# A change to a kernel

A Trainium2 kernel in raw Bass. Each change is traced through the code before it is run; then its result is given, and at the end why.

## The inputs

From the reference program:

~~~python
kernel_name = 'mk_gnn_ffn_d1_gnn_r32_bd2e38'
~~~

The reference program's inputs, by name, type and shape:

~~~text
x: float32 [3125, 256]
src: int32 [53125]
dst: int32 [53125]
L0_gnn_w: float32 [1]
L0_gnn_W1: float32 [64, 256]
L0_gnn_W2: float32 [32, 64]
L0_gnn_W3: float32 [256, 32]
L0_ffn_gamma: float32 [256]
L0_ffn_beta: float32 [256]
L0_ffn_Wr: float32 [256, 8]
L0_ffn_br: float32 [8]
L0_ffn_W1: float32 [8, 256, 512]
L0_ffn_b1: float32 [8, 512]
L0_ffn_W2: float32 [8, 512, 256]
L0_ffn_b2: float32 [8, 256]
~~~

## The kernel

This version passes the check below. Parts that the changes do not touch are left out, as marked.

~~~python
from contextlib import ExitStack
import concourse.bass as bass
from concourse import mybir
from concourse.alu_op_type import AluOpType as ALU
F32 = mybir.dt.float32
BF16 = mybir.dt.bfloat16
F16 = mybir.dt.float16
I32 = mybir.dt.int32
ACT = mybir.ActivationFunctionType
AX = mybir.AxisListType
P = 128
N = 3125
E = 53125
D = 256
T = 125
NT = N // T
G = 5
NG = NT // G
# ... lines 19 to 25 left out
WC2 = WC + 1
WB = 8
NBUF = 3
# ... lines 29 to 34 stand in the diff
MIN_QUADS = -(-(-(-2 * N // P)) // 4)
MAX_QUADS = NB // 4
EPS = 1e-5
# ... lines 38 to 41 left out
def build(nc, x, src, dst, gnn_w, gW1, gW2, gW3, gamma, beta, Wr, br, W1, b1, W2, b2, out):
    ctx = ExitStack()
    with ctx:
        def sb(name, shape, dt, where=ctx):
            return where.enter_context(nc.sbuf_tensor(name, shape, dt))
        def sem(name):
            return ctx.enter_context(nc.semaphore(name))
# ... lines 49 to 56 stand in the diff
        iota = sb("iota", [P, P], F32)
        count_up = sb("count_up", [P, P], BF16)
        part = sb("part", [P, 1], F32)
# ... lines 60 to 67 left out
        gW1T = sb("gW1T", [P, KD, F1], F32)
        gW2T = sb("gW2T", [F1, F2], F32)
        gW3T = sb("gW3T", [P, D], F32)
        h2T = sb("h2T", [P, G, T], F32)
        wr_sb = sb("wr_sb", [P, KD, NX], F32)
        wr_gam = sb("wr_gam", [P, KD, NX], F32)
        br_sb = sb("br_sb", [T, NX], F32)
        br_bet = sb("br_bet", [T, NX], F32)
        gamT = sb("gamT", [P, KD], F32)
        betT = sb("betT", [P, KD], F32)
        w_sb = sb("w_sb", [P, 1], F32)
# ... lines 79 to 87 stand in the diff
        rounds_f = sb("rounds_f", [1, 4], F32)
        rounds_i = sb("rounds_i", [1, 1], I32)
        psum = ctx.enter_context(nc.psum_tensor("psum", [P, 8, 512], F32))
        acc = psum[:, 0:4, :].rearrange("p b c -> p (b c)")
        L = {n: sem("load_" + n) for n in ("dst", "src", "nextrow", "small", "few", "experts")}
        x_in = [sem(f"load_x{g}") for g in range(NG)]
        c_pool, c_dve, c_pe = sem("const_pool"), sem("const_dve"), sem("const_pe")
        c_act, c_more = sem("const_act"), sem("const_more")
        link_dve, link_round, link_late = sem("link_dve"), sem("link_round"), sem("link_late")
        hi_got, kl_ready, kl_stored = sem("hi_got"), sem("kl_ready"), sem("kl_stored")
        crossing, rows_psum, rows_used = sem("crossing"), sem("rows_psum"), sem("rows_used")
        unsorted_dve, unsorted_pe = sem("unsorted_dve"), sem("unsorted_pe")
        start_dve, start_pe, size_dve, size_pe = sem("start_dve"), sem("start_pe"), sem("size_dve"), sem("size_pe")
        idx_ready, got_key = sem("idx_ready"), sem("got_key")
        rounds_ready = sem("rounds_ready")
        gW1_centred, var_ready, std_ready, rstd_ready = sem("gW1_centred"), sem("var_ready"), sem("std_ready"), sem("rstd_ready")
        xT_psum, xT_sb, z_psum, z_sb = sem("xT_psum"), sem("xT_sb"), sem("z_psum"), sem("z_sb")
        res_sum, zhi, zrest, zmid, zsplit = sem("res_sum"), sem("zhi"), sem("zrest"), sem("zmid"), sem("zsplit")
        keyT_psum, keyT_sb = sem("keyT_psum"), sem("keyT_sb")
        onehots, win_psum, win_sb = sem("onehots"), sem("win_psum"), sem("win_sb")
        at_in, applied, cts_pad = [[sem(f"at_in{i}_{k}") for k in range(2)] for i in range(NBUF)], sem("applied"), sem("cts_pad")
        y_ready, yT_psum, yT_sb = sem("y_ready"), sem("yT_psum"), sem("yT_sb")
# ... lines 110 to 129 stand in the diff
        gath = sb("gath", [T, NG, CH, 2], F32, early)
        keyT = sb("keyT", [P, 2, NW, 2], BF16, early)
        stats = sb("stats", [T, NT, 6], F32, early)
# ... lines 133 to 136 left out
        xT = sb("xT", [P, 2, 3, 2 * KD * T], F32, early)
        zres = sb("zres", [T, NT, F1], F32, early)
        z3 = sb("z3", [T, NT, 3, F1], BF16, early)
        gW1_sb = sb("gW1_sb", [F1, D], F32, early)
# ... lines 141 to 169 left out
        lt = ExitStack()
        w1_sb = sb("w1_sb", [P, NX, KD, H], F32, lt)
        w2_sb = sb("w2_sb", [P, NX, KH, D], F32, lt)
        b2_sb = sb("b2_sb", [P, NX, D], F32, lt)
        gidx = sb("gidx", [P, NB], I32, lt)
# ... lines 175 to 181 stand in the diff
        stats2 = sb("stats2", [T, NT, 6], F32, mlp)
        mv2 = sb("mv2", [T, NT, 2], F32, mlp)
        std_2 = sb("std_2", [T, NT], F32, mlp)
        rstd2 = sb("rstd2", [T, NT], F32, mlp)
        shift2 = sb("shift2", [T, NT], F32, mlp)
        tokT = sb("tokT", [P, KD, G, T], F32, mlp)
        mlp.close()
        route = ExitStack()
        rt = [sb(f"rt{i}", [T, NT, NX], F32, route) for i in range(4)]
        mask = sb("mask", [T, 2, NT, NX], F32, route)
        sel = sb("sel", [T, NT, NX], BF16, route)
        tot = sb("tot", [P, NX, NT], F32, route)
        blk = sb("blk", [P, 4, NX], F32, route)
        pos = sb("pos", [T, 2, NT], F32, route)
        pblk = sb("pblk", [T, 2, NT], F32, route)
        pblk16 = sb("pblk16", [T, 2, NT, 2], BF16, route)
        plane16 = sb("plane16", [T, 2, NT, 2], BF16, route)
        tile16 = sb("tile16", [T, NT, 2], BF16, route)
        pairno16 = sb("pairno16", [T, 2, NT, 2], BF16, route)
        oh_lane = sb("oh_lane", [T, 2, NT, P], BF16, route)
        oh_blk = sb("oh_blk", [T, 2, NT, NB], BF16, route)
# ... lines 203 to 218 stand in the diff
        lt.close()
        def chain(eng, s):
            st = {"base": 0, "n": 0}
            def done(ins):
                st["n"] += 1
                ins.then_inc(s, 1)
            def settle():
                eng.wait_ge(s, st["base"] + st["n"])
            def start(base):
                st["base"], st["n"] = base, 0
            return done, settle, start, st
        def spread(eng, to, from_, s):
            for p0, p1 in ((0, 112), (112, T)):
                eng.dma_start(to[p0:p1], from_[p0:p1]).then_inc(s, 16)
# ... lines 233 to 238 left out
        H3 = (6, 7, 0)
        TURN = (1, 2)
        ALL_BUT_LAST = NT - G
        halves = ((0, 3), (3, 5))
        SET = 5
        def at_count(r, i, par, half=1):
            return at_in[par][half], (r * FILLED[par] + i + 1) * 16
# ... lines 246 to 259 stand in the diff
                for par in range(NBUF):
                    body(NBUF * i + NBUF + par, i + 1, par)
            body(NT - 1, (NT - 1) // NBUF, (NT - 1) % NBUF)
        def middle_quads(eng):
            return eng.value_load(quads_i[0:1, 0:1], min_val=MIN_QUADS - 3, max_val=MAX_QUADS - 3)
        def all_blocks(eng, middle, body):
            for b in range(8):
                body(b, b % 4, b // 4, False)
            with eng.Fori(2, middle + 2) as i:
# ... lines 269 to 272 left out
        def static(b):
            return isinstance(b, int)
        @block.sync
        def _(sp):
# ... lines 277 to 290 left out
            sp.dma_start(w_sb[:], gnn_w.rearrange("(a b) -> a b", a=1).broadcast_to([P, 1])).then_inc(L["few"], 16)
            for to, from_ in ((gamT, gamma), (betT, beta)):
                sp.dma_start(to[:], from_.rearrange("(k p) -> p k", p=P), allow_slow_non_contiguous=True).then_inc(L["few"], 16)
            sp.dma_start(br_sb[:], br.rearrange("(a d) -> a d", a=1).broadcast_to([T, NX])).then_inc(L["few"], 16)
# ... lines 295 to 310 left out
            sp.nop(nofuse=True)
            sp.wait_ge(y_ready, 1)
            sp.dma_start(w1_sb[:].rearrange("p e k h -> p (e k) h"),
                         W1.rearrange("e (k p) h -> p (e k) h", p=P)).then_inc(L["experts"], 16)
            sp.dma_start(w2_sb[:].rearrange("p e k h -> p (e k) h"),
# ... lines 316 to 335 stand in the diff
                      allow_small_or_imprecise_dtypes=True).then_inc(c_pool, 1)
            pool.iota(part[:], pattern=[[0, 1]], base=0, channel_multiplier=1,
                      allow_small_or_imprecise_dtypes=True).then_inc(c_pool, 1)
            pool.iota(key_thr[:], pattern=[[NT * WD, NW]], base=-NT * HALF_RANGE, channel_multiplier=0,
                      allow_small_or_imprecise_dtypes=True).then_inc(c_pool, 1)
            pool.iota(dst_thr[:], pattern=[[T * WD, NG]], base=-HALF_RANGE, channel_multiplier=WD,
                      allow_small_or_imprecise_dtypes=True).then_inc(c_pool, 1)
# ... lines 343 to 348 left out
            pool.memset(pad[:], NO_EDGE).then_inc(c_pool, 1)
            pool.memset(start_f[:, NG:NG + 1], float(E)).then_inc(c_pool, 1)
            pool.memset(gW3T[:], 0.0).then_inc(c_more, 1)
# ... lines 352 to 357 stand in the diff
                      allow_small_or_imprecise_dtypes=True).then_inc(c_more, 1)
            pool.iota(count_up[:], pattern=[[1, P]], base=0, channel_multiplier=0,
                      allow_small_or_imprecise_dtypes=True).then_inc(c_more, 1)
            def gather_edges():
                for g in range(NG):
                    pool.indirect_dma_start(out=gath[:, g, :, :].rearrange("p c k -> p (c k)"), out_offset=None,
                                            in_=kl_dram,
                                            in_offset=bass.IndirectOffsetOnAxis(ap=start_i[:, g:g + 1], axis=0)
# ... lines 366 to 371 left out
            with pool.Fori(0, n_rounds) as r:
# ... lines 373 to 375 left out
                pool.nop(nofuse=True)
                gather_edges()
            def gather_column(b, j):
                pool.tensor_copy(gcol[:, j:j + 1], gidx[:, ds(b, 1)]).then_inc(gcol_ready, 1)
            def scatter_column(b, j, i):
                if not (static(b) and b < 4):
                    pool.wait_ge(scattered[j], 16 * i)
                pool.tensor_copy(scol[:, j:j + 1], sidx[:, ds(b, 1)]).then_inc(scol_ready, 1)
            def gather_block(b, j):
                pool.wait_ge(gcol_ready, b + 1)
                pool.nop(nofuse=True)
# ... lines 387 to 419 stand in the diff
        def _(act):
            for g in (0, 2, 4):
                load_x(act, g)
            act.wait_ge(c_pool, 12)
            act.wait_ge(L["src"], 32)
            act.activation(hi_f[:], edge_i[:, 1, :], ACT.Identity, bias=hi_bias[0:T, 0:1], scale=1.0 / T).then_inc(hi_got, 1)
            for k in (1, 2):
                act.wait_ge(hi_got, k)
                act.activation(hi_f[:], hi_f[:], ACT.Identity, bias=hi_bias[0:T, k:k + 1]).then_inc(hi_got, 1)
# ... lines 429 to 431 left out
            act.wait_ge(c_more, 2)
            act.copy(gW3T[0:F2, :], psum[0:F2, 7, 160:160 + D]).then_inc(c_act, 1)
# ... lines 434 to 441 left out
            def deviation(g):
                act.wait_ge(var_ready, g + 1)
                act.activation(std[:, g * G:(g + 1) * G], mv[:, g * G:(g + 1) * G, 1], ACT.Sqrt,
                               bias=eps[0:T, :]).then_inc(std_ready, 1)
# ... lines 446 to 492 left out
            def relu_y(g):
                for h, (t0, t1) in enumerate(halves):
                    act.wait_ge(yT_psum, g * 2 + h + 1)
                    act.activation(y1T[:, t0:t1, :].rearrange("p t n -> p (t n)"), psum[0:F1, 4 + h, 0:(t1 - t0) * T],
                                   ACT.Relu).then_inc(yT_sb, 1)
            def relu_h2(g):
                for h, (t0, t1) in enumerate(halves):
                    act.wait_ge(h2_psum, g * 2 + h + 1)
                    act.activation(h2T[0:F2, t0:t1, :].rearrange("p t n -> p (t n)"), psum[0:F2, 4 + h, 0:(t1 - t0) * T],
                                   ACT.Relu).then_inc(h2_sb, 1)
            def deviation2(g):
                act.wait_ge(tok_var, g + 1)
                act.activation(std_2[:, g * G:(g + 1) * G], mv2[:, g * G:(g + 1) * G, 1], ACT.Sqrt,
                               bias=eps2[0:T, :], scale=1.0 + EPS).then_inc(tok_std, 1)
# ... lines 507 to 513 stand in the diff
                    act.wait_ge(tokT_psum, g * G + t + 1)
                    act.copy(tokT[:, :, t, :], psum[:, TURN[(g * G + t) % len(TURN)], 0:KD * T].rearrange(
                        "p (k n) -> p k n", k=KD)).then_inc(tokT_sb, 1)
            act.wait_ge(L["few"], 80)
            for k in range(KD):
# ... lines 519 to 522 left out
            for k in range(NG + 1):
# ... lines 524 to 529 left out
                    relu_h2(k + 1)
                if k >= 1:
# ... lines 532 to 539 stand in the diff
                e = act.value_load(ebi[0:1, ds(b, 1)], min_val=0, max_val=NX - 1)
                if not (static(b) and b < 2):
                    act.wait_ge(up_psum, b - 1)
                act.copy(w1_now[:, j % 2, :, :].rearrange("p k h -> p (k h)"),
                         w1_sb[:, ds(e, 1), :, :].rearrange("p a k h -> p (a k h)")).then_inc(w1_copied, 1)
            copy_w1(0, 0)
            def block(b, j, i, last):
# ... lines 547 to 549 left out
                if not (static(b) and b < 2):
                    act.wait_ge(down_psum, b - 1)
# ... lines 552 to 561 stand in the diff
            pe.wait_ge(gW1_centred, 1)
            pe.wait_ge(L["small"], 64)
            for k in range(KD):
                pe.transpose(psum[:, 7, k * F1:(k + 1) * F1], gW1_sb[:, k * P:(k + 1) * P], ident[0:F1, 0:F1])
            pe.transpose(psum[0:F1, 7, 2 * F1:2 * F1 + F2], gW2_sb[:], ident[0:F2, 0:F2])
            for k in range(KD):
# ... lines 568 to 614 left out
            first_layer(3)
            turn_x_rows(4)
# ... lines 617 to 623 stand in the diff
                pe.matmul(psum[:, 5, :], ones16[0:1, :], zeros16[:], start=True, stop=True).then_inc(s_, 1)
            pe.wait_ge(zsplit, NG)
            n_rounds = pe.value_load(rounds_i[0:1, 0:1], min_val=1, max_val=MAX_ROUNDS)
# ... lines 627 to 682 left out
            def third_layer(g):
                for i in range(len(H3)):
                    if g >= 1:
                        pe.wait_ge(h3_used, (g - 1) * len(H3) + i + 1)
# ... lines 687 to 713 left out
            for k in range(NG + 2):
# ... lines 715 to 718 left out
                if k == 0:
                    pe.wait_ge(y_ready, NG)
                    pe.wait_ge(wr_ready, 1)
                    for i in range(KD):
                        last = pe.matmul(psum[0:T, 3, P - NX:P], betT[:, i:i + 1].broadcast_to([P, T]), wr_sb[:, i, :],
                                         start=(i == 0), stop=(i == KD - 1))
                    last.then_inc(bias_psum, 1)
                if k < NG:
                    third_layer(k)
                if k + 1 < NG:
# ... lines 729 to 735 stand in the diff
            pe.matmul(psum[:, 6, 0:2 * NB], ones16[0:1, :], zeros16[:, 0:2 * NB], start=True, stop=True)
            for k in range(2):
                pe.wait_ge(pair_oh, k + 1)
                for t in range(NT):
                    last = pe.matmul(psum[:, 6, 0:2 * NB].rearrange("p (v b) -> p v b", v=2), oh_lane[:, k, t, :],
# ... lines 741 to 743 left out
            pe.wait_ge(slots_ready, 1)
            def turn_x(b, j, i):
# ... lines 746 to 750 left out
                last.then_inc(xgT_psum, 1)
            def up_mm(b, j):
# ... lines 753 to 756 left out
                for c in range(KH):
                    for k in range(KD):
                        last = pe.matmul(psum[:, j % 2, c * P:(c + 1) * P],
                                         w1_now[:, j % 2, k, c * P:(c + 1) * P],
                                         xgT[:, j % 2, k, :], start=(k == 0), stop=(k == KD - 1))
                last.then_inc(up_psum, 1)
            def down_mm(b, j):
                e = pe.value_load(ebi[0:1, ds(b, 1)], min_val=0, max_val=NX - 1)
                pe.wait_ge(gelu_sb, b + 1)
                if not (static(b) and b < 2):
                    pe.wait_ge(down_sb, b - 1)
                for k in range(KH):
# ... lines 769 to 774 stand in the diff
                    turn_x(b + 1, (j + 1) % 4, i if j < 3 else i + 1)
                up_mm(b, j)
                if not (static(b) and b < 1):
                    down_mm(b - 1, (j - 1) % 4)
            middle = middle_quads(pe)
            all_blocks(pe, middle, expert_step)
            down_mm(4 * (middle + 2) + 3, 3)
        @block.vector
        def _(dve):
            done, settle, start, st = chain(dve, link_dve)
            def floor_of(out, in_, add, scale):
                done(dve.tensor_scalar(out, in_, add, scale, ALU.add, ALU.mult))
                settle()
                done(dve.tensor_scalar(out, out, 0.5, MAGIC, ALU.subtract, ALU.add))
                settle()
                done(dve.tensor_scalar(out, out, MAGIC, None, ALU.subtract))
                settle()
            dve.wait_ge(c_pool, 2)
            dve.tensor_scalar(ident[:], iota[:], part[:], None, ALU.is_equal).then_inc(c_dve, 1)
            dve.tensor_scalar(later[:], iota[:], part[:], None, ALU.is_gt).then_inc(c_dve, 1)
# ... lines 795 to 806 left out
            dve.tensor_scalar(passed[:], key_thr[0:T, :], ends[:, 1:2], None, ALU.is_gt).then_inc(crossing, 1)
            settle()
            dve.wait_ge(crossing, 1)
            dve.tensor_tensor(crossed[:], begun[:], passed[:], ALU.subtract).then_inc(crossing, 1)
# ... lines 811 to 817 left out
            dve.scalar_tensor_tensor(kl_f[:, :, 0], dst16[:, 0:EC], float(NT), hi_f[:], ALU.mult, ALU.add).then_inc(kl_ready, 1)
            dve.scalar_tensor_tensor(kl_f[:, :, 1], hi_f[:], -float(T), edge_i[:, 1, :], ALU.mult, ALU.add).then_inc(kl_ready, 1)
# ... lines 820 to 827 left out
            def scales(g):
                dve.wait_ge(std_ready, g + 1)
                dve.reciprocal(rstd[:, g * G:(g + 1) * G], std[:, g * G:(g + 1) * G]).then_inc(rstd_ready, 1)
# ... lines 831 to 838 left out
            dve.scalar_tensor_tensor(cnt[:, 2, :], psum[0:T, 0:NG, EC + 1], float(EC), cnt[:, 1, :], ALU.mult, ALU.add).then_inc(rows_used, 1)
# ... lines 840 to 855 left out
            dve.tensor_scalar(start_f[:, 0:NG], cnt[:, 2, :], flag[0:T, 1:2], None, ALU.mult).then_inc(start_dve, 1)
# ... lines 857 to 867 left out
            def rest_of_hi(g):
                grp = slice(g * G, (g + 1) * G)
                dve.wait_ge(zhi, g + 1)
                dve.tensor_tensor(zres[:, grp, :], z[:, grp, :], z3[:, grp, 0, :], ALU.subtract).then_inc(zrest, 1)
            def rest_of_mid(g):
                grp = slice(g * G, (g + 1) * G)
                dve.wait_ge(zmid, g + 1)
                dve.tensor_tensor(z3[:, grp, 2, :], zres[:, grp, :], z3[:, grp, 1, :], ALU.subtract).then_inc(zsplit, 1)
# ... lines 876 to 895 left out
                rest_of_mid(g - 1)
            rest_of_mid(NG - 1)
# ... lines 898 to 904 stand in the diff
            dve.wait_ge(got_key, 16 * NG)
            for par in range(NBUF):
                last = dve.memset(cts[:, par, :, T:P], 0.0)
            last.then_inc(cts_pad, 1)
            with dve.Fori(0, n_rounds) as r:
                start(r)
                dve.wait_ge(got_key, (r + 1) * 16 * NG)
                for i, (w0, w1) in enumerate(((0, 4 * T), (4 * T, NW))):
                    dve.wait_ge(keyT_psum, r * 4 + i + 1)
                    shape = [P, w1 - w0, 2]
                    dve.tensor_tensor(keyT[:, 0, w0:w1, :], psum[:, 4 + i, 0:w1 - w0].unsqueeze(2).broadcast_to(shape),
                                      key_thr[:, w0:w1].unsqueeze(2).broadcast_to(shape), ALU.subtract).then_inc(keyT_sb, 1)
# ... lines 917 to 920 left out
                def onehot(kt, par, i):
# ... lines 922 to 924 left out
                    shape = [P, q1 - q0, n // 2, 2]
                    keys = keyT[:, a, ds(kt * NQ + q0, q1 - q0), :]
                    counts = count_up[:, 0:n].rearrange("p (n w) -> p n w", w=2)
                    dve.tensor_tensor(to[:, par, q0:q1, :].rearrange("p q (n w) -> p q n w", w=2),
                                      counts.unsqueeze(1).broadcast_to(shape), keys.unsqueeze(2).broadcast_to(shape),
                                      ALU.is_equal).then_inc(onehots, 1)
# ... lines 931 to 942 left out
            for t in range(NT):
                dve.tensor_scalar(res[:, t, :], res[:, t, :], scale[:, 0, t:t + 1], scale[:, 1, t:t + 1],
                                  ALU.mult, ALU.add).then_inc(res_sum, 1)
            dve.wait_ge(res_sum, NT)
            dve.wait_ge(applied, SET + n_rounds * NT)
            def y_group(g):
                dve.scalar_tensor_tensor(y1[:, g * G:(g + 1) * G, :].rearrange("p t f -> p (t f)"),
                                         z[:, g * G:(g + 1) * G, :].rearrange("p t f -> p (t f)"), w_sb[0:T, :],
                                         acc[0:T, g * G * F1:(g + 1) * G * F1], ALU.mult, ALU.add).then_inc(y_ready, 1)
            def residual_group(g):
                for i in range(len(H3)):
                    dve.wait_ge(h3_psum, g * len(H3) + i + 1)
# ... lines 955 to 958 left out
                    last.then_inc(h3_used, 1)
                dve.wait_ge(h3_used, (g + 1) * len(H3))
# ... lines 961 to 967 left out
            def scales2(g):
# ... lines 969 to 972 left out
                dve.scalar_tensor_tensor(shift2[:, grp], mv2[:, grp, 0], -1.0, rstd2[:, grp], ALU.mult, ALU.mult).then_inc(tok_scale, 1)
# ... lines 974 to 984 left out
            def top_two(t0, t1):
                ts, n = slice(t0, t1), t1 - t0
                shape = [T, n, NX]
                def over_experts(v):
                    return v.unsqueeze(2).broadcast_to(shape)
                def largest(v, m, a):
# ... lines 991 to 996 left out
                    done(dve.tensor_reduce(a, rt[1][:, ts, :], AX.X, ALU.min))
                    settle()
                def chosen(k, a):
                    done(dve.tensor_tensor(mask[:, k, ts, :], ex_m8[:, ts, :], over_experts(a), ALU.is_equal))
                dve.tensor_tensor(logit[:, ts, :], psum[0:T, 3, P + t0 * NX:P + t1 * NX].rearrange("p (t e) -> p t e", e=NX),
                                  br_bet[:].unsqueeze(1).broadcast_to(shape), ALU.add).then_inc(logit_sb, 1)
                dve.wait_ge(logit_sb, 1 if t0 == 0 else 2)
                largest(logit[:, ts, :], top[:, 0, ts], top[:, 1, ts])
                chosen(0, top[:, 1, ts])
                settle()
# ... lines 1007 to 1024 stand in the diff
                done(dve.tensor_tensor_scan(tot[:, e, :], ones[:, 0:NT], total[:, :, e], 0.0, ALU.mult, ALU.add))
            settle()
            floor_of(blk[:, 0, :], tot[:, :, NT - 1], P - 0.5, 1.0 / P)
            done(dve.tensor_tensor_scan(blk[:, 1, :], ones[:, 0:NX], blk[:, 0, :], 0.0, ALU.mult, ALU.add))
            settle()
            done(dve.tensor_tensor(blk[:, 2, :], blk[:, 1, :], blk[:, 0, :], ALU.subtract))
            settle()
            done(dve.tensor_scalar(blk[:, 3, :], blk[:, 2, :], float(P), None, ALU.mult))
            done(dve.tensor_tensor(rt[3][:], psum[0:T, 4, 0:NT * NX].rearrange("p (t e) -> p t e", e=NX),
                                   tot[0:T, :, :].rearrange("p e t -> p t e"), ALU.add))
# ... lines 1035 to 1055 left out
            for k in range(2):
                def over(v, n):
                    return v.unsqueeze(2).broadcast_to([T, NT, n // 2, 2])
                def counts(n):
                    return count_up[0:T, 0:n].rearrange("p (n w) -> p n w", w=2).unsqueeze(1).broadcast_to([T, NT, n // 2, 2])
                def halves_of(v):
                    return v.rearrange("p t (n w) -> p t n w", w=2)
                done(dve.tensor_tensor(halves_of(oh_lane[:, k]), counts(P), over(plane16[:, k], P), ALU.is_equal))
                done(dve.tensor_tensor(halves_of(oh_blk[:, k]), counts(NB), over(pblk16[:, k], NB), ALU.is_equal))
                settle()
# ... lines 1066 to 1082 stand in the diff
            done(dve.tensor_copy(slot[:, 1, :], psum[:, 6, NB:2 * NB]))
# ... lines 1084 to 1117 stand in the diff
                if not (static(b) and b < 2):
                    dve.wait_ge(up_psum, b - 1)
                for k in range(KD):
# ... lines 1121 to 1126 stand in the diff
                if not (static(b) and b < 2):
                    dve.wait_ge(gelu_sb, b - 1)
                dve.tensor_tensor(up[:, j % 2, :, :], psum[:, j % 2, :].rearrange("p (c n) -> p c n", n=P),
                                  b1T[:, ds(e, 1), :].rearrange("p a c -> p (a c)").unsqueeze(2).broadcast_to([P, KH, P]),
                                  ALU.add).then_inc(up_sb, 1)
            def add_b2(b, j, i):
                e = dve.value_load(ebi[0:1, ds(b, 1)], min_val=0, max_val=NX - 1)
                dve.wait_ge(down_psum, b + 1)
# ... lines 1135 to 1164 stand in the diff
def kernel(**inputs):
    import numpy as _np
    import concourse.bacc as _bacc
# ... lines 1168 to 1171 left out
    for name in _INS:
        a = _np.ascontiguousarray(inputs[name])
        arrays[f"in_{name}_dram"] = a
        args.append(nc.dram_tensor(f"in_{name}_dram", a.shape, _mybir.dt.from_np(a.dtype), kind="ExternalInput").ap())
    for i, (shape, dtype) in enumerate(_OUTS):
# ... lines 1177 to 1181 left out
~~~

## The check

Each version is built for the chip and then run in the instruction-level simulator with its race detector on. The run must end, and the outputs must be finite and agree with the reference within bounds. A version can fail by a data race, a semaphore race, a deadlock, NaN or inf, wrong values, a read of memory that it has not written, or a refusal by the build. The simulator fills memory that was never written with NaN and refuses most reads of bytes that still belong to an earlier tile.

## Change 1, to the kernel above

~~~diff
--- before.py
+++ after.py
@@ -29,6 +29,7 @@
 NC = -(-NQ // WB)
 MAX_ROUNDS = -(-E // CH)
 NX = 8
+DW = D + 2
 H = 512
 KD, KH = D // P, H // P
 NB = (2 * N + NX * (P - 1)) // P
@@ -49,8 +50,7 @@
         def ds(start, size):
             return bass.DynSlice(start, size)
         kl_dram = nc.dram_tensor("edge_key_lo", [E + CH, 2], F32, kind="Internal").ap()
-        tok_dram = nc.dram_tensor("token_rows", [N, D], F32, kind="Internal").ap()
-        pair_dram = nc.dram_tensor("pair_rows", [2 * N + NB * P, D], F32, kind="Internal").ap()
+        tok_dram = nc.dram_tensor("token_rows", [N + 1, DW], F32, kind="Internal").ap()
         res = sb("res", [T, NT, D], F32)
         z = sb("z", [T, NT, F1], F32)
         ident = sb("ident", [P, P], F32)
@@ -79,9 +79,9 @@
         tile1 = sb("tile1", [T, NT], F32)
         ex_m8 = sb("ex_m8", [T, NT, NX], F32)
         logit = sb("logit", [T, NT, NX], F32)
-        wgt = sb("wgt", [T, NT, 2], F32)
+        zero_row = sb("zero_row", [1, DW], F32)
+        tok_id = sb("tok_id", [T, 2, 2], F32)
         top = sb("top", [T, 12, NT], F32)
-        low_quads = sb("low_quads", [1, 1], I32)
         key_thr = sb("key_thr", [P, NW], F32)
         dst_thr = sb("dst_thr", [T, NG], F32)
         hi_bias = sb("hi_bias", [P, 3], F32)
@@ -110,20 +110,20 @@
         h2_psum, h2_sb, h3_psum = sem("h2_psum"), sem("h2_sb"), sem("h3_psum")
         tok_var, tok_std, tok_scale, tok_norm = sem("tok_var"), sem("tok_std"), sem("tok_scale"), sem("tok_norm")
         h3_used = sem("h3_used")
+        res_stored, wgt_exp, wgt_ready = sem("res_stored"), sem("wgt_exp"), sem("wgt_ready")
         tok_stored, tokT_psum, tokT_sb = sem("tok_stored"), sem("tokT_psum"), sem("tokT_sb")
         wr_ready, bias_psum, logit_psum = sem("wr_ready"), sem("bias_psum"), sem("logit_psum")
         bias_sb, logit_sb = sem("bias_sb"), sem("logit_sb")
-        r_dve, r_pe, r_act = sem("r_dve"), sem("r_pe"), sem("r_act")
+        r_dve, r_pe = sem("r_dve"), sem("r_pe")
         pair_oh, pair_mm = sem("pair_oh"), sem("pair_mm")
+        spare_dve, spare_pe, sidx_ready = sem("spare_dve"), sem("spare_pe"), sem("sidx_ready")
         slots_ready, gcol_ready, scol_ready = sem("slots_ready"), sem("gcol_ready"), sem("scol_ready")
         xg_in = [sem(f"xg_in{i}") for i in range(4)]
         xgT_psum, xgT_sb, up_psum, up_sb = sem("xgT_psum"), sem("xgT_sb"), sem("up_psum"), sem("up_sb")
         w1_copied, gelu_sb = sem("w1_copied"), sem("gelu_sb")
-        down_psum, down_sb = sem("down_psum"), sem("down_sb")
+        down_psum, biased, down_sb = sem("down_psum"), sem("biased"), sem("down_sb")
+        w_masked, w_ready = sem("w_masked"), sem("w_ready")
         scattered = [sem(f"scattered{i}") for i in range(4)]
-        low_in = [sem(f"low_in{g}") for g in range(NG)]
-        fin_in = [sem(f"fin_in{g}") for g in range(NG)]
-        fin_half, fin_done, out_stored = sem("fin_half"), sem("fin_done"), sem("out_stored")
         early = ExitStack()
         start_f = sb("start_f", [T, NG + 1], F32, early)
         start_i = sb("start_i", [T, NG], I32, early)
@@ -175,7 +175,14 @@
         sidx = sb("sidx", [P, NB], I32, lt)
         ebi = sb("ebi", [1, NB], I32, lt)
         quads_i = sb("quads_i", [1, 1], I32, lt)
-        tok = sb("tok", [T, NT, D], F32, lt)
+        tok = sb("tok", [T, NT, DW], F32, lt)
+        which = sb("which", [P, NB, 2], F32, lt)
+        gcol = sb("gcol", [P, 4], I32, lt)
+        scol = sb("scol", [P, 4], I32, lt)
+        xg = sb("xg", [P, 4, DW], F32, lt)
+        w_pair = sb("w_pair", [P, 4, 2], F32, lt)
+        w_row = sb("w_row", [P, 4], F32, lt)
+        w1_now = sb("w1_now", [P, 2, KD, H], F32, lt)
         mlp = ExitStack()
         y1 = sb("y1", [T, NT, F1], F32, mlp)
         y1T = sb("y1T", [F1, G, T], F32, mlp)
@@ -203,16 +210,18 @@
         oh_val = sb("oh_val", [T, 2, 2, NT, NB], BF16, route)
         slot = sb("slot", [P, 6, NB], F32, route)
         pair_no = sb("pair_no", [T, 2], F32, route)
-        spare_row = sb("spare_row", [P, 1], F32, route)
+        spare_lane = sb("spare_lane", [T, 2, 2, NX], F32, route)
+        spare_lane16 = sb("spare_lane16", [T, 2 * NX, 2], BF16, route)
+        oh_spare = sb("oh_spare", [T, 2, NX, P], BF16, route)
+        owns16 = sb("owns16", [T, NX, NB], BF16, route)
+        spare_val = sb("spare_val", [T, 2, NX, NB], BF16, route)
+        unused = sb("unused", [P, 2, NB], F32, route)
+        first_col = sb("first_col", [P, NB], F32, route)
         quads_f = sb("quads_f", [1, 2], F32, route)
-        ebt = sb("ebt", [1, NB, NX], F32, route)
-        ebf = sb("ebf", [1, NB], F32, route)
+        ebt = sb("ebt", [P, NB, NX], F32, route)
+        ebf = sb("ebf", [P, NB], F32, route)
         route.close()
-        gcol = sb("gcol", [P, 4], I32, lt)
-        scol = sb("scol", [P, 4], I32, lt)
-        xg = sb("xg", [P, 4, D], F32, lt)
         xgT = sb("xgT", [P, 2, KD, P], F32, lt)
-        w1_now = sb("w1_now", [P, 2, KD, H], F32, lt)
         up = sb("up", [P, 2, KH, P], F32, lt)
         hT = sb("hT", [P, 2, KH, P], F32, lt)
         yb = sb("yb", [P, 4, D], F32, lt)
@@ -246,14 +255,9 @@
         PARTS = ((0, 12), (12, NT))
         def bank_of(c):
             return 4 + 2 * (c % 2)
-        def fin(g):
-            n = G * D
-            flat = w1_sb[0:T].rearrange("p e k h -> p (e k h)")
-            return flat[:, g * n:(g + 1) * n].rearrange("p (t d) -> p t d", t=G)
         x_t = x.rearrange("(t p) d -> p t d", p=T)
         out_t = out.rearrange("(t p) d -> p t d", p=T)
-        tok_t = tok_dram.rearrange("(t p) d -> p t d", p=T)
-        pair_t = pair_dram[0:2 * N, :].rearrange("(t p k) d -> p t k d", p=T, k=2)
+        tok_t = tok_dram[0:N, :].rearrange("(t p) d -> p t d", p=T)
         block = ctx.enter_context(nc.Block())
         def later_tiles(eng, body):
             with eng.Fori(0, (NT - 4) // NBUF) as i:
@@ -316,20 +320,13 @@
                          W2.rearrange("e (k p) h -> p (e k) h", p=P)).then_inc(L["experts"], 16)
             sp.dma_start(b2_sb[:], b2.rearrange("(a e) h -> a e h", a=1).broadcast_to([P, NX, D])).then_inc(L["experts"], 16)
             for g in range(NG):
+                sp.wait_ge(h3_used, (g + 1) * len(H3))
+                spread(sp, out_t[:, g * G:(g + 1) * G, :], res[:, g * G:(g + 1) * G, :], res_stored)
+            sp.dma_start(tok_dram[N:N + 1, :], zero_row[:]).then_inc(tok_stored, 16)
+            for g in range(NG):
                 sp.wait_ge(tok_norm, (g + 1) * G)
+                sp.wait_ge(wgt_ready, 1 if g < NG - 1 else 2)
                 spread(sp, tok_t[:, g * G:(g + 1) * G, :], tok[:, g * G:(g + 1) * G, :], tok_stored)
-            sp.wait_ge(tok_stored, 32 * NG)
-            sp.wait_ge(slots_ready, 1)
-            lower = sp.value_load(low_quads[0:1, 0:1], min_val=1, max_val=MAX_QUADS)
-            for i in range(4):
-                sp.wait_ge(scattered[i], 16 * lower)
-            for g in range(NG):
-                spread(sp, tok[:, g * G:(g + 1) * G, :], pair_t[:, g * G:(g + 1) * G, 0, :], low_in[g])
-            middle = middle_quads(sp)
-            for i in range(4):
-                sp.wait_ge(scattered[i], 16 * (middle + 3))
-            for g in range(NG):
-                spread(sp, fin(g), pair_t[:, g * G:(g + 1) * G, 1, :], fin_in[g])
         @block.gpsimd
         def _(pool):
             pool.iota(iota[:], pattern=[[1, P]], base=0, channel_multiplier=0,
@@ -352,6 +349,9 @@
             pool.memset(h2T[:].rearrange("p t n -> p (t n)"), 0.0).then_inc(c_more, 1)
             pool.memset(ones16[:], 1.0).then_inc(c_more, 1)
             pool.memset(zeros16[:], 0.0).then_inc(c_more, 1)
+            pool.memset(zero_row[:], 0.0).then_inc(c_more, 1)
+            pool.iota(tok_id[:], pattern=[[1, 2], [T, 2]], base=0, channel_multiplier=1,
+                      allow_small_or_imprecise_dtypes=True).then_inc(c_more, 1)
             pool.iota(tile1[:], pattern=[[1, NT]], base=1, channel_multiplier=0,
                       allow_small_or_imprecise_dtypes=True).then_inc(c_more, 1)
             pool.iota(ex_m8[:], pattern=[[0, NT], [1, NX]], base=-NX, channel_multiplier=0,
@@ -387,33 +387,38 @@
                 pool.indirect_dma_start(out=xg[:, j, :], out_offset=None, in_=tok_dram,
                                         in_offset=bass.IndirectOffsetOnAxis(ap=gcol[:, j:j + 1], axis=0)
                                         ).then_inc(xg_in[j], 16)
-            def scatter_block(b, j):
+            def scatter_block(b, j, i):
                 pool.wait_ge(scol_ready, b + 1)
                 pool.wait_ge(down_sb, b + 1)
                 pool.nop(nofuse=True)
-                pool.indirect_dma_start(out=pair_dram, out_offset=bass.IndirectOffsetOnAxis(ap=scol[:, j:j + 1], axis=0),
-                                        in_=yb[:, j, :], in_offset=None).then_inc(scattered[j], 16)
+                if not (static(b) and b < 1):
+                    pool.wait_ge(scattered[(j - 1) % 4], 16 * (i + 1 if j >= 1 else i))
+                pool.nop(nofuse=True)
+                pool.indirect_dma_start(out=out, out_offset=bass.IndirectOffsetOnAxis(ap=scol[:, j:j + 1], axis=0),
+                                        in_=yb[:, j, :], in_offset=None, compute_op=ALU.add).then_inc(scattered[j], 16)
             def block(b, j, i, last):
                 scatters = not (static(b) and b < 2)
                 if scatters:
                     scatter_column(b - 2, (j - 2) % 4, i if j >= 2 else i - 1)
                 if not last:
-                    pool.wait_ge(xgT_psum, b + 1)
+                    pool.wait_ge(w_masked, b + 1)
                     gather_column(b + 4, j)
                     gather_block(b + 4, j)
                 if scatters:
-                    scatter_block(b - 2, (j - 2) % 4)
+                    scatter_block(b - 2, (j - 2) % 4, i if j >= 2 else i - 1)
             pool.wait_ge(slots_ready, 1)
-            pool.wait_ge(tok_stored, 32 * NG)
+            pool.wait_ge(tok_stored, 32 * NG + 16)
             for j in range(4):
                 gather_column(j, j)
             for j in range(4):
                 gather_block(j, j)
+            pool.wait_ge(sidx_ready, 1)
+            pool.wait_ge(res_stored, 32 * NG)
             middle = middle_quads(pool)
             all_blocks(pool, middle, block)
             for j in (2, 3):
                 scatter_column(4 * (middle + 2) + j, j, middle + 2)
-                scatter_block(4 * (middle + 2) + j, j)
+                scatter_block(4 * (middle + 2) + j, j, middle + 2)
             for j in range(4):
                 pool.wait_ge(scattered[j], 16 * (middle + 3))
         @block.scalar
@@ -507,7 +512,7 @@
             def normalise2(g):
                 act.wait_ge(tok_scale, g + 1)
                 for t in range(g * G, (g + 1) * G):
-                    act.activation(tok[:, t, :], res[:, t, :], ACT.Identity, bias=shift2[:, t:t + 1],
+                    act.activation(tok[:, t, 0:D], res[:, t, :], ACT.Identity, bias=shift2[:, t:t + 1],
                                    scale=rstd2[:, t:t + 1]).then_inc(tok_norm, 1)
             def copy_tokT(g):
                 for t in range(G):
@@ -532,8 +537,9 @@
                     if k >= 2:
                         act.wait_ge(logit_psum, k - 1)
                     copy_tokT(k - 1)
-            act.wait_ge(r_dve, 1)
-            act.activation(top[:, 3, :], top[:, 3, :], ACT.Exp).then_inc(r_act, 1)
+            for i, ts in enumerate((slice(0, ALL_BUT_LAST), slice(ALL_BUT_LAST, NT))):
+                act.wait_ge(r_dve, i + 1)
+                act.activation(top[:, 3, ts], top[:, 3, ts], ACT.Exp).then_inc(wgt_exp, 1)
             act.wait_ge(L["experts"], 48)
             act.wait_ge(slots_ready, 1)
             def copy_w1(b, j):
@@ -552,10 +558,6 @@
                 act.activation(hT[:, j % 2, :, :].rearrange("p k n -> p (k n)"),
                                up[:, j % 2, :, :].rearrange("p k n -> p (k n)"), ACT.Gelu).then_inc(gelu_sb, 1)
             all_blocks(act, middle_quads(act), block)
-            for g in range(NG):
-                act.wait_ge(fin_done, g + 1)
-                spread(act, out_t[:, g * G:(g + 1) * G, :], res[:, g * G:(g + 1) * G, :], out_stored)
-            act.wait_ge(out_stored, 32 * NG)
         @block.tensor
         def _(pe):
             pe.wait_ge(c_dve, 1)
@@ -617,7 +619,7 @@
             first_layer(4)
             pe.wait_ge(zhi, NG)
             pe.wait_ge(rounds_ready, 1)
-            pe.wait_ge(c_more, 7)
+            pe.wait_ge(c_more, 9)
             for b in range(4):
                 pe.matmul(psum[:, b, :], ones16[0:1, :], zeros16[:], start=True, stop=True).then_inc(applied, 1)
             for s_ in (applied, win_psum):
@@ -729,7 +731,7 @@
                     second_layer(k + 1)
                 if 0 <= k - 1 < NG:
                     turn_tokens(k - 1)
-            pe.wait_ge(r_dve, 2)
+            pe.wait_ge(r_dve, 3)
             selv = sel[:].rearrange("p t e -> p (t e)")
             pe.matmul(psum[0:T, 4, 0:NT * NX], later[0:T, 0:T], selv, start=True, stop=True)
             pe.matmul(psum[:, 5, 0:NT * NX], ones16[0:T, :], selv, start=True, stop=True).then_inc(r_pe, 1)
@@ -769,6 +771,12 @@
                     last = pe.matmul(psum[:, 4 + j % 2, 0:D], hT[:, j % 2, k, :], w2_sb[:, ds(e, 1), k, :].rearrange("p a h -> p (a h)"),
                                      start=(k == 0), stop=(k == KH - 1))
                 last.then_inc(down_psum, 1)
+            pe.wait_ge(spare_dve, 2)
+            for t in range(2):
+                for e in range(NX):
+                    last = pe.matmul(psum[:, 2, 0:NB], oh_spare[:, t, e, :], spare_val[:, t, e, :],
+                                     start=(t == 0 and e == 0), stop=(t == 1 and e == NX - 1))
+            last.then_inc(spare_pe, 1)
             turn_x(0, 0, 0)
             def expert_step(b, j, i, last):
                 if not (last and j == 3):
@@ -898,7 +906,7 @@
             done(dve.tensor_scalar(scale[:, 0, :], rstd[:], 1.0, None, ALU.add))
             done(dve.scalar_tensor_tensor(scale[:, 1, :], mv[:, :, 0], -1.0, rstd[:], ALU.mult, ALU.mult))
             settle()
-            dve.wait_ge(c_more, 7)
+            dve.wait_ge(c_more, 9)
             dve.wait_ge(rounds_ready, 1)
             n_rounds = dve.value_load(rounds_i[0:1, 0:1], min_val=1, max_val=MAX_ROUNDS)
             done, settle, start, st = chain(dve, link_round)
@@ -1007,18 +1015,24 @@
                 done(dve.scalar_tensor_tensor(rt[2][:, ts, :], mask[:, 0, ts, :], -BIG, logit[:, ts, :], ALU.mult, ALU.add))
                 settle()
                 largest(rt[2][:, ts, :], top[:, 2, ts], top[:, 4, ts])
-                done(dve.tensor_tensor(top[:, 5, ts], top[:, 1, ts], top[:, 4, ts], ALU.min))
-                done(dve.tensor_tensor(top[:, 6, ts], top[:, 1, ts], top[:, 4, ts], ALU.max))
-                settle()
-                chosen(0, top[:, 5, ts])
-                chosen(1, top[:, 6, ts])
-                settle()
+                dve.tensor_tensor(top[:, 3, ts], top[:, 2, ts], top[:, 0, ts], ALU.subtract).then_inc(r_dve, 1)
+                chosen(1, top[:, 4, ts])
+                settle()
+            def weights(t0, t1):
+                ts = slice(t0, t1)
+                dve.wait_ge(wgt_exp, 1 if t0 == 0 else 2)
+                done(dve.tensor_scalar(top[:, 0, ts], top[:, 3, ts], 1.0, None, ALU.add))
+                settle()
+                done(dve.reciprocal(tok[:, ts, D], top[:, 0, ts]))
+                settle()
+                dve.tensor_tensor(tok[:, ts, D + 1], tok[:, ts, D], top[:, 3, ts], ALU.mult).then_inc(wgt_ready, 1)
             dve.wait_ge(logit_psum, NG - 1)
             top_two(0, ALL_BUT_LAST)
+            weights(0, ALL_BUT_LAST)
             dve.wait_ge(logit_psum, NG)
             top_two(ALL_BUT_LAST, NT)
-            dve.tensor_tensor(top[:, 3, :], top[:, 2, :], top[:, 0, :], ALU.subtract).then_inc(r_dve, 1)
             dve.tensor_tensor(sel[:], mask[:, 0, :, :], mask[:, 1, :, :], ALU.add).then_inc(r_dve, 1)
+            weights(ALL_BUT_LAST, NT)
             dve.wait_ge(r_pe, 1)
             total = psum[:, 5, 0:NT * NX].rearrange("p (t e) -> p t e", e=NX)
             for e in range(NX):
@@ -1066,17 +1080,14 @@
                 done(dve.tensor_tensor(halves_of(oh_val[:, k, 0]), halves_of(oh_blk[:, k]), over(tile16[:], NB), ALU.mult))
                 dve.tensor_tensor(halves_of(oh_val[:, k, 1]), halves_of(oh_blk[:, k]), over(pairno16[:, k], NB),
                                   ALU.mult).then_inc(pair_oh, 1)
-            done(dve.tensor_tensor(ebt[:], iota[0:1, 0:NB].unsqueeze(2).broadcast_to([1, NB, NX]),
-                                   blk[0:1, 1, :].unsqueeze(1).broadcast_to([1, NB, NX]), ALU.is_ge))
+            done(dve.tensor_tensor(ebt[:], iota[:, 0:NB].unsqueeze(2).broadcast_to([P, NB, NX]),
+                                   blk[:, 1, :].unsqueeze(1).broadcast_to([P, NB, NX]), ALU.is_ge))
             settle()
             done(dve.tensor_reduce(ebf[:], ebt[:], AX.X, ALU.add))
             floor_of(quads_f[:, 0:1], blk[0:1, 1, NX - 1:NX], 3.5, 0.25)
             done(dve.tensor_scalar(quads_i[:], quads_f[:, 0:1], -3.0, None, ALU.add))
             settle()
-            floor_of(quads_f[:, 1:2], blk[0:1, 2, NX - 1:NX], 3.5, 0.25)
-            done(dve.tensor_scalar(low_quads[:], quads_f[:, 1:2], 1.0, None, ALU.max))
-            settle()
-            done(dve.tensor_scalar(ebi[:], ebf[:], float(NX - 1), None, ALU.min))
+            done(dve.tensor_scalar(ebi[:], ebf[0:1, :], float(NX - 1), None, ALU.min))
             settle()
             dve.wait_ge(pair_mm, 2)
             done(dve.tensor_copy(slot[:, 0, :], psum[:, 6, 0:NB]))
@@ -1084,34 +1095,52 @@
             settle()
             floor_of(slot[:, 2, :], slot[:, 1, :], 0.5, 0.5)
             done(dve.scalar_tensor_tensor(slot[:, 3, :], slot[:, 0, :], float(T), slot[:, 2, :], ALU.mult, ALU.add))
-            done(dve.scalar_tensor_tensor(slot[:, 4, :], slot[:, 0, :], float(2 * T), slot[:, 1, :], ALU.mult, ALU.add))
-            settle()
-            done(dve.tensor_scalar(gidx[:], slot[:, 3, :], -float(T), 0.0, ALU.add, ALU.max))
             done(dve.tensor_scalar(slot[:, 5, :], slot[:, 0, :], 0.0, None, ALU.is_equal))
-            done(dve.tensor_scalar(spare_row[:], part[:], float(2 * N + 2 * T), None, ALU.add))
-            settle()
-            done(dve.tensor_scalar(slot[:, 2, :], iota[:, 0:NB], float(P), spare_row[:], ALU.mult, ALU.add))
-            settle()
-            done(dve.tensor_tensor(slot[:, 3, :], slot[:, 5, :], slot[:, 2, :], ALU.mult))
-            settle()
-            done(dve.scalar_tensor_tensor(sidx[:], slot[:, 4, :], -float(2 * T), slot[:, 3, :], ALU.add, ALU.add))
-            settle()
-            dve.engine_nop().then_inc(slots_ready, 1)
-            dve.wait_ge(r_act, 1)
-            done(dve.tensor_scalar(top[:, 0, :], top[:, 3, :], 1.0, None, ALU.add))
-            done(dve.tensor_tensor(top[:, 7, :], top[:, 1, :], top[:, 4, :], ALU.is_lt))
-            done(dve.tensor_tensor(top[:, 8, :], top[:, 1, :], top[:, 4, :], ALU.is_gt))
-            settle()
-            done(dve.reciprocal(top[:, 9, :], top[:, 0, :]))
-            settle()
-            done(dve.tensor_tensor(top[:, 10, :], top[:, 9, :], top[:, 3, :], ALU.mult))
-            settle()
-            for k in range(2):
-                done(dve.tensor_tensor(top[:, 0, :], top[:, 9, :], top[:, 7 + k, :], ALU.mult))
-                done(dve.tensor_tensor(top[:, 11, :], top[:, 10, :], top[:, 8 - k, :], ALU.mult))
-                settle()
-                done(dve.tensor_tensor(wgt[:, :, k], top[:, 0, :], top[:, 11, :], ALU.add))
-                settle()
+            settle()
+            done(dve.tensor_scalar(slot[:, 4, :], slot[:, 3, :], -float(T), None, ALU.add))
+            settle()
+            dve.scalar_tensor_tensor(gidx[:], slot[:, 5, :], float(N + T), slot[:, 4, :], ALU.mult, ALU.add).then_inc(slots_ready, 1)
+            done(dve.tensor_tensor(spare_lane[:, 0], tot[0:T, :, NT - 1].unsqueeze(1).broadcast_to([T, 2, NX]), rt[2][:, 0:2, :],
+                                   ALU.subtract))
+            done(dve.tensor_tensor(owns16[:, 1:NX, :], ebt[0:T, :, 0:NX - 1].rearrange("p b e -> p e b"),
+                                   ebt[0:T, :, 1:NX].rearrange("p b e -> p e b"), ALU.subtract))
+            done(dve.tensor_scalar(owns16[:, 0, :], ebt[0:T, :, 0], -1.0, 1.0, ALU.mult, ALU.add))
+            settle()
+            done(dve.tensor_tensor(spare_lane[:, 1], spare_lane[:, 0], tok_id[:, 0, :].unsqueeze(2).broadcast_to([T, 2, NX]),
+                                   ALU.add))
+            for t in range(2):
+                last = dve.tensor_scalar(spare_val[:, t], owns16[:], tok_id[:, 1, t:t + 1], None, ALU.mult)
+            last.then_inc(spare_dve, 1)
+            settle()
+            done(dve.scalar_tensor_tensor(spare_lane16[:], sel[:, 0:2, :].rearrange("p t e -> p (t e)").unsqueeze(2).broadcast_to(
+                [T, 2 * NX, 2]), float(2 * P), spare_lane[:, 1].rearrange("p t e -> p (t e)").unsqueeze(2).broadcast_to(
+                [T, 2 * NX, 2]), ALU.mult, ALU.add))
+            settle()
+            shape = [T, 2 * NX, P // 2, 2]
+            dve.tensor_tensor(oh_spare[:].rearrange("p t e (n w) -> p (t e) n w", w=2),
+                              count_up[0:T, :].rearrange("p (n w) -> p n w", w=2).unsqueeze(1).broadcast_to(shape),
+                              spare_lane16[:].unsqueeze(2).broadcast_to(shape), ALU.is_equal).then_inc(spare_dve, 1)
+            done(dve.scalar_tensor_tensor(which[:, :, 1], slot[:, 2, :], -2.0, slot[:, 1, :], ALU.mult, ALU.add))
+            done(dve.tensor_scalar(unused[:, 0, :], iota[:, 0:NB], blk[:, 1, NX - 1:NX], None, ALU.is_ge))
+            done(dve.tensor_scalar(unused[:, 1, :], iota[:, 0:NB], blk[:, 1, NX - 1:NX], None, ALU.is_lt))
+            done(dve.memset(first_col[:, 0:1], 1.0))
+            done(dve.tensor_tensor(first_col[:, 1:NB], ebf[:, 1:NB], ebf[:, 0:NB - 1], ALU.is_gt))
+            done(dve.memset(slot[:, 3, 0:1], 0.0))
+            settle()
+            done(dve.tensor_scalar(which[:, :, 0], which[:, :, 1], -1.0, 1.0, ALU.mult, ALU.add))
+            done(dve.tensor_tensor(slot[:, 3, 1:NB], slot[:, 4, 0:NB - 1], unused[:, 1, 1:NB], ALU.mult))
+            done(dve.tensor_tensor(first_col[:], first_col[:], unused[:, 1, :], ALU.mult))
+            settle()
+            done(dve.scalar_tensor_tensor(slot[:, 0, :], unused[:, 0, :], part[:], slot[:, 3, :], ALU.mult, ALU.add))
+            settle()
+            done(dve.scalar_tensor_tensor(slot[:, 1, :], first_col[:], -float(2 * N), slot[:, 0, :], ALU.mult, ALU.add))
+            settle()
+            dve.wait_ge(spare_pe, 1)
+            done(dve.scalar_tensor_tensor(slot[:, 0, :], psum[:, 2, 0:NB], -1.0, slot[:, 1, :], ALU.add, ALU.max))
+            settle()
+            done(dve.tensor_tensor(slot[:, 3, :], slot[:, 0, :], slot[:, 5, :], ALU.mult))
+            settle()
+            dve.scalar_tensor_tensor(sidx[:], slot[:, 4, :], 0.0, slot[:, 3, :], ALU.max, ALU.add).then_inc(sidx_ready, 1)
             dve.wait_ge(L["experts"], 48)
             def copy_x(b, j):
                 dve.wait_ge(xgT_psum, b + 1)
@@ -1121,6 +1150,14 @@
                     last = dve.tensor_scalar(xgT[:, j % 2, k, :], psum[:, 6 + j % 2, k * P:(k + 1) * P], gamT[:, k:k + 1],
                                              betT[:, k:k + 1], ALU.mult, ALU.add)
                 last.then_inc(xgT_sb, 1)
+            def mask_weights(b, j):
+                if not (static(b) and b < 4):
+                    dve.wait_ge(down_sb, b - 3)
+                dve.tensor_tensor(w_pair[:, j, :], xg[:, j, D:DW], which[:, ds(b, 1), :].rearrange("p a k -> p (a k)"),
+                                  ALU.mult).then_inc(w_masked, 1)
+            def row_weight(b, j):
+                dve.wait_ge(w_masked, b + 1)
+                dve.tensor_tensor(w_row[:, j:j + 1], w_pair[:, j, 0:1], w_pair[:, j, 1:2], ALU.add).then_inc(w_ready, 1)
             def add_b1(b, j):
                 e = dve.value_load(ebi[0:1, ds(b, 1)], min_val=0, max_val=NX - 1)
                 dve.wait_ge(up_psum, b + 1)
@@ -1135,30 +1172,25 @@
                 if not (static(b) and b < 4):
                     dve.wait_ge(scattered[j], 16 * i)
                 dve.tensor_tensor(yb[:, j, :], psum[:, 4 + j % 2, 0:D], b2_sb[:, ds(e, 1), :].rearrange("p a h -> p (a h)"),
-                                  ALU.add).then_inc(down_sb, 1)
+                                  ALU.add).then_inc(biased, 1)
+                dve.wait_ge(w_ready, b + 1)
+                dve.wait_ge(biased, b + 1)
+                dve.tensor_scalar(yb[:, j, :], yb[:, j, :], w_row[:, j:j + 1], None, ALU.mult).then_inc(down_sb, 1)
             def expert_step(b, j, i, last):
                 if not (last and j == 3):
                     copy_x(b + 1, (j + 1) % 4)
+                    mask_weights(b + 1, (j + 1) % 4)
                 add_b1(b, j)
+                if not (last and j == 3):
+                    row_weight(b + 1, (j + 1) % 4)
                 if not (static(b) and b < 1):
                     add_b2(b - 1, (j - 1) % 4, i if j >= 1 else i - 1)
             copy_x(0, 0)
+            mask_weights(0, 0)
+            row_weight(0, 0)
             middle = middle_quads(dve)
             all_blocks(dve, middle, expert_step)
             add_b2(4 * (middle + 2) + 3, 3, middle + 2)
-            def add_pair_rows(g, k, rows):
-                for i in range(G):
-                    t = g * G + i
-                    last = dve.scalar_tensor_tensor(res[:, t, :], rows[:, i, :], wgt[:, t, k:k + 1], res[:, t, :],
-                                                    ALU.mult, ALU.add)
-                last.then_inc((fin_half, fin_done)[k], 1)
-            for g in range(NG):
-                dve.wait_ge(low_in[g], 32)
-                add_pair_rows(g, 0, tok[:, g * G:(g + 1) * G, :])
-            for g in range(NG):
-                dve.wait_ge(fin_in[g], 32)
-                dve.wait_ge(fin_half, g + 1)
-                add_pair_rows(g, 1, fin(g))
 _INS = ['x', 'src', 'dst', 'L0_gnn_w', 'L0_gnn_W1', 'L0_gnn_W2', 'L0_gnn_W3', 'L0_ffn_gamma', 'L0_ffn_beta',
         'L0_ffn_Wr', 'L0_ffn_br', 'L0_ffn_W1', 'L0_ffn_b1', 'L0_ffn_W2', 'L0_ffn_b2']
 _OUTS = [((N, D), 'float32')]
~~~

### Trace

1. Diff in order.
 - DW = 258. tok_dram becomes [N+1, DW]; pair_dram goes.
 - wgt and low_quads go; zero_row and tok_id come.
 - Semaphores: res_stored, wgt_exp, wgt_ready, spare_dve, spare_pe, sidx_ready, biased, w_masked, w_ready.
 - tok widens; which, gcol, scol, xg, w_pair, w_row, w1_now sit below mlp/route. Route gains spare buffers; ebt and ebf get 128 partitions.
 - sp stores res to out, then zero_row, then tok. pool gets two c_more increments and accumulating scatters into out.
 - act: exp in two parts, final store gone. pe: c_more 9, r_dve 3, spare matmuls in bank 2.
 - dve: rank-ordered weights, new index arithmetic, mask_weights/row_weight, scaled yb; the final combine goes.

2. c_more. Printed increments: gW3T, h2T, ones16, zeros16, zero_row, tok_id, tile1, ex_m8, count_up = 9. The waits say 9, and act's wait of 2 still names the first two. zero_row is read by sp after h3_used, which dve raises after its own c_more 9, so the write is ordered.

3. Aliasing. Does an early gather hit route bytes still in use? Pool starts on slots_ready, earlier than before, but xg, gcol, scol and w1_now now lie outside route. xgT, up, hT and yb still overlay route. The first writer is dve's copy_x(0,0), after the wait on spare_pe, and PE's spare matmuls have read oh_spare and spare_val by then. hT follows up_sb. Closed by `dve.wait_ge(spare_pe, 1)`.

4. Space, for what can be summed. Experts take 73,728 bytes; tok 25,800; xg 4,128; w1_now 8,192, giving about 113 KB of lt. Route: oh_lane 12,800, oh_blk 5,600, oh_val 11,200, rt 3,200, oh_spare 4,096, ebt and spare_val 1,792 each, small ones; about 46 KB. Printed persistent buffers come to about 40 KB, res the largest. That is near 200 KB against about 208 KiB usable; some allocations are left out, so it cannot be finished, but no overrun shows.

5. Weights. top_two writes top[:,3] = second − first with r_dve 1, then 2; sel gives 3, as PE waits. act waits 1, 2. Does weights(0, 20), placed before the last top_two, deadlock? act reaches exp after its k loop, whose last printed waits are logit_psum ≥ 4 and tokT_psum ≤ 25; dve already required logit_psum ≥ 4, and turn_tokens(4) needs tok_norm only from act's normalise2. The first logit_sb increment precedes weights. No printed wait loops back. sp needs wgt_ready 1 for groups 0–3 and 2 for group 4: tiles 0–19 and 20–24, matching. The reciprocal is settled before the product that increments wgt_ready.

6. out. sp waits h3_used 3(g+1), then reads res; nothing modifies res afterwards. res_stored gets 5×2×16 = 160 = 32·NG, waited by pool before scattering. tok_stored gets 160+16, waited as 32·NG+16. The removed out_stored wait is replaced by pool's final `scattered[j], 16 * (middle + 3)`.

7. Scatter order. The Trainium skill states that an accumulating DMA loses updates beside another access to the same bytes, and that indices within one DMA must be unique. b=1: waits scattered[0] ≥ 16. b=4 (j=0,i=1): scattered[3] ≥ 16, which is block 3. Last, j=3, i=middle+2: scattered[2] ≥ 16(middle+3). Each scatter therefore follows the previous one's full completion. Accumulation is issued from gpsimd, as required.

8. Unique indices. A real slot gives slot4 = token. An empty slot has slot0 = 0, slot4 = −125; gidx = 3250−125 = 3125 = N, the zero row. Its sidx is max(−125,0) plus a spare.
 - Non-first block of an expert: spare = slot4[b−1] in that lane. That block is full and of the same expert, so its tokens are distinct and absent here.
 - Unused block: owns16 is zero, psum−1 = −1, slot1 = lane, rows 0–127.
 - First block with padding means n_e < 128. Slot1 carries −6250 and is negative, so max takes psum−1. With rt[2] the exclusive rank, lane = n_e + id − rank; among 250 tokens at least 250−n_e are unselected, covering the 128−n_e empty lanes. Selected tokens get +256 and cannot match count_up.
 bf16 suffices: token+1 ≤ 250 is exact.

9. rt[2]'s final writer is in left-out lines. If it held a slot instead of a rank, would large experts break? Extra matches of unselected tokens would be at unique lanes, still disjoint from tokens of the expert; whether selected tokens with their +256 could then match too is not worked out here. Only a small expert would lose coverage; with 6250 pairs over 8 experts such a count is unlikely, though not printed.

10. tok_id: pattern gives p + a + 125t, so a=0 is the token and a=1 is token+1. which[:,:,1] = pairno − 2·floor(pairno/2), the rank k; `which` 0 is 1−k. The gathered columns D, D+1 are the rank 0 and rank 1 weights. An empty slot has zeros in both, so it adds 0.

11. Bank 2. Earlier user: tokens turned through TURN (1,2), all copied by act before logits, and r_dve 3 follows logits. Spare matmuls accumulate 16 with one start; the first start clears, the rest add. dve reads after spare_pe. Expert work uses 0/1, 4/5, 6/7. Bank 6 is overwritten by turn_x(0) after slots_ready, by which time both slot copies are settled.

12. Step operands. mask_weights(b) reads xg after copy_x(b) waited xgT_psum b+1, and PE's transposes follow the gather; the xg_in wait itself is in left-out lines. pool's refill waits w_masked b+1, so both PE's and dve's reads precede it. w_pair reuse: mask_weights(4) waits down_sb 1, i.e. add_b2(0) done, which waited w_ready 1. w_row reuse is covered by the same wait. In expert_step(b), mask_weights(b+1) waits down_sb b−2, issued in step b−2: available.

13. Pool/dve cycle? Pool block b waits w_masked b+1, raised in dve step b−1 before add_b2(b−2). That add_b2 waits for scatter b−6, which pool issued in block b−4. No cycle. yb is written, `biased` waited, scaled in place, then down_sb; pool's scatter waits down_sb.

14. slots_ready comes earlier; who relied on it? ebi and quads_i are settled before it, gidx carries the increment, and sidx has sidx_ready, waited by pool before any scatter_column. scol reads are covered.

15. Operand legality: one PSUM input in the max instruction, matmul operands on 125 partitions in bf16, SBUF inputs all starting at partition 0. Nothing illegal appears.

16. Weighing: no printed fault. The riskiest new access is the accumulating scatter into out, closed by the wait on `scattered[(j - 1) % 4]`, by res_stored, and by the unique spare rows. Residual doubt: unseen space total and rt[2]. A pass is the forecast.

Verdict before the run: it passes the check (chance of passing: 79 in 100).

### Result

The version passed the check. It also gave the right result on a Trainium2 chip.

## Why change 1 passed

A near version failed with a data race:

~~~text
RaceCondition: Single-core race (core 0)
WRITE(xg) without proper synchronization with prior op READ(rt2) which is DVE instruction #423, but this WRITE is only synchronized with DVE instructions through #422. The current op is SDMA packets on SWDGE queue 0 (qPoolDynamic) engines 0,1,2,3,4,5,6,7,8,9,10,11,12,13,14,15 (#11 on engine 0).
Prior Instruction I-4780 : DVE TensorTensor out=[dt.float32@spare_lane_set:[[32, 125], [1, 16]]] in=[dt.float32@tot_set+24:[[200, 125], [0, 2], [25, 8]], dt.float32@rt2_set:[[200, 125], [1, 16]]] op=AluOpType.subtract  update:S[link_late]++1
[cut]
~~~

From that version to this one:

~~~diff
--- before.py
+++ after.py
@@ -178,4 +178,10 @@
         tok = sb("tok", [T, NT, DW], F32, lt)
         which = sb("which", [P, NB, 2], F32, lt)
+        gcol = sb("gcol", [P, 4], I32, lt)
+        scol = sb("scol", [P, 4], I32, lt)
+        xg = sb("xg", [P, 4, DW], F32, lt)
+        w_pair = sb("w_pair", [P, 4, 2], F32, lt)
+        w_row = sb("w_row", [P, 4], F32, lt)
+        w1_now = sb("w1_now", [P, 2, KD, H], F32, lt)
         mlp = ExitStack()
         y1 = sb("y1", [T, NT, F1], F32, mlp)
@@ -216,11 +222,5 @@
         ebf = sb("ebf", [P, NB], F32, route)
         route.close()
-        gcol = sb("gcol", [P, 4], I32, lt)
-        scol = sb("scol", [P, 4], I32, lt)
-        xg = sb("xg", [P, 4, DW], F32, lt)
-        w_pair = sb("w_pair", [P, 4, 2], F32, lt)
-        w_row = sb("w_row", [P, 4], F32, lt)
         xgT = sb("xgT", [P, 2, KD, P], F32, lt)
-        w1_now = sb("w1_now", [P, 2, KD, H], F32, lt)
         up = sb("up", [P, 2, KH, P], F32, lt)
         hT = sb("hT", [P, 2, KH, P], F32, lt)
~~~

The change raises `slots_ready` early, on the `gidx` instruction, while `dve` and `pe` still use `route` buffers to build `sidx`. On that signal `pool` gathers into `xg` and `act` copies into `w1_now`. Both, starting on that signal, must therefore not share bytes with a `route` buffer that work after the signal still uses. Allocating `gcol`, `scol`, `xg`, `w_pair`, `w_row` and `w1_now` in `lt` ahead of `mlp = ExitStack()` ensures this, since they stay live when `route` takes its space.

In the near version they came after `route.close()` and reused its bytes. The message names the pair: the gather's WRITE(xg) against READ(rt2) by the `spare_lane` subtract, DVE #423, with the write ordered only through #422. The subtract stands directly after the `gidx` line, so #422 is likely that one. The rule is in the code and the message: a wait covers only work up to its increment.

The kernel before the change also placed `gcol`, `scol`, `xg` and `w1_now` after `route.close()`; it had no `w_pair` or `w_row`. There `dve.engine_nop().then_inc(slots_ready, 1)` followed the settled `sidx`, the last use of `route`.

`xgT`, `up`, `hT` and `yb` still overlay `route`. `dve` writes `xgT`, `up` and `yb` after its own route work and `dve.wait_ge(spare_pe, 1)`; `hT` is computed from `up`. The message shown names only `xg`; it does not show whether `w1_now` also raced in the near version.

The trace in hindsight. The forecast was right. Step 3 decided it: it saw that the gather starts on an earlier `slots_ready`, that `xg` and `w1_now` lie outside `route`, and that the remaining overlays wait on `spare_pe`. Steps 7 and 13 recount correctly: block 4 waits for `scattered[3]` at 16, and `add_b2(b-2)` needs scatter b−6, issued in pool block b−4. Step 4 left the space total open; the build settles that it fits. Steps 8 and 9 rested on the left-out writer of `rt[2]`; the right result shows no fault there for the inputs run. Step 12 left the `xg_in` wait to unprinted lines, and step 3's `up_sb` order and step 6's "nothing modifies res afterwards" also rest partly on them; no race was reported there.

To carry over. When a change moves a ready signal earlier, list every buffer that the released engines write and check that none shares bytes with a buffer that work after the signal still reads, by the order in which the scopes are opened and closed.
